# A change to a kernel

A Trainium2 kernel in Tile for eight cores. Each change is traced through the code before it is run; then its result is given, and at the end why.

## The reference

~~~python
import numpy as np
import jax
import jax.numpy as jnp
def _softmax(x, axis=-1):
    return jax.nn.softmax(x, axis=axis)
def _gelu(x):
    return jax.nn.gelu(x, approximate=True)
def _silu(x):
    return jax.nn.silu(x)
def _sigmoid(x):
    return jax.nn.sigmoid(x)
def _layernorm(x, axis=-1, eps=1e-05):
    m = jnp.mean(x, axis=axis, keepdims=True)
    v = jnp.var(x, axis=axis, keepdims=True)
    return (x - m) / jnp.sqrt(v + eps)
def _scatter_add(tgt, idx, src, axis=0):
    return tgt.at[idx].add(src)
def _segment_sum(src, seg, n):
    return jax.ops.segment_sum(src, seg, n)
kernel_name = 'mk_seq_preln_d1_jaxref_r8_d3fe8d'
def setup_float32(seed: int=0):
    np.random.seed(seed)
    _w = jnp.asarray
    def _L0_attn_setup():
        import jax, jax.numpy as jnp
        import numpy as np
        H = 8
        LN_EPS = 1e-05
        key = jax.random.key(0)
        ks = jax.random.split(key, 4)
        B, S, D = (4, 256, 128)
        x = jax.random.normal(ks[0], (B, S, D), dtype=jnp.float32)
        sc = 1.0 / np.sqrt(D)
        Wq = jax.random.normal(ks[1], (D, D), dtype=jnp.float32) * sc
        Wk = jax.random.normal(ks[2], (D, D), dtype=jnp.float32) * sc
        Wv = jax.random.normal(ks[3], (D, D * H), dtype=jnp.float32) * sc
        return {'x': x, 'Wq': Wq, 'bq': jnp.zeros((D,), jnp.float32), 'Wk': Wk, 'bk': jnp.zeros((D,), jnp.float32), 'Wv': Wv, 'bv': jnp.zeros((D * H,), jnp.float32), 'gamma': jnp.ones((D,), jnp.float32), 'beta': jnp.zeros((D,), jnp.float32)}
    _L0_attn_in = _L0_attn_setup()
    def _L0_ffn_setup():
        import jax, jax.numpy as jnp
        import numpy as np
        NUM_EXPERTS = 8
        TOP_K = 2
        D_MODEL = 128
        D_HID = 512
        BATCH, SEQ = (2, 256)
        key = jax.random.key(0)
        ks = jax.random.split(key, 5)
        s = 0.02
        return {'x': jax.random.normal(ks[0], (BATCH, SEQ, D_MODEL), dtype=jnp.float32), 'Wg': jax.random.normal(ks[1], (D_MODEL, NUM_EXPERTS), dtype=jnp.float32) * s, 'bg': jnp.zeros((NUM_EXPERTS,), dtype=jnp.float32), 'W0': jax.random.normal(ks[2], (NUM_EXPERTS, D_MODEL, D_HID), dtype=jnp.float32) * s, 'b0': jnp.zeros((NUM_EXPERTS, D_HID), dtype=jnp.float32), 'W1': jax.random.normal(ks[3], (NUM_EXPERTS, D_MODEL, D_HID), dtype=jnp.float32) * s, 'b1': jnp.zeros((NUM_EXPERTS, D_HID), dtype=jnp.float32), 'W2': jax.random.normal(ks[4], (NUM_EXPERTS, D_HID, D_MODEL), dtype=jnp.float32) * s, 'b2': jnp.zeros((NUM_EXPERTS, D_MODEL), dtype=jnp.float32)}
    _L0_ffn_in = _L0_ffn_setup()
    _d = {'L0_attn_x': _L0_attn_in['x'], 'L0_attn_Wq': _L0_attn_in['Wq'], 'L0_attn_bq': _L0_attn_in['bq'], 'L0_attn_Wk': _L0_attn_in['Wk'], 'L0_attn_bk': _L0_attn_in['bk'], 'L0_attn_Wv': _L0_attn_in['Wv'], 'L0_attn_bv': _L0_attn_in['bv'], 'L0_attn_gamma': _L0_attn_in['gamma'], 'L0_attn_beta': _L0_attn_in['beta'], 'L0_ffn_Wg': _L0_ffn_in['Wg'], 'L0_ffn_bg': _L0_ffn_in['bg'], 'L0_ffn_W0': _L0_ffn_in['W0'], 'L0_ffn_b0': _L0_ffn_in['b0'], 'L0_ffn_W1': _L0_ffn_in['W1'], 'L0_ffn_b1': _L0_ffn_in['b1'], 'L0_ffn_W2': _L0_ffn_in['W2'], 'L0_ffn_b2': _L0_ffn_in['b2']}
    _x0 = _d['L0_attn_x']
    _d['L0_attn_x'] = jax.random.normal(jax.random.fold_in(jax.random.key(0), 1), (2, 2048, 128), dtype=_x0.dtype)
    del _x0
    return _d
def reference_float32(L0_attn_x, L0_attn_Wq, L0_attn_bq, L0_attn_Wk, L0_attn_bk, L0_attn_Wv, L0_attn_bv, L0_attn_gamma, L0_attn_beta, L0_ffn_Wg, L0_ffn_bg, L0_ffn_W0, L0_ffn_b0, L0_ffn_W1, L0_ffn_b1, L0_ffn_W2, L0_ffn_b2):
    def _L0_attn_ref(x, Wq, bq, Wk, bk, Wv, bv, gamma, beta):
        import jax, jax.numpy as jnp
        import numpy as np
        H = 8
        LN_EPS = 1e-05
        B, S, D = x.shape
        dk = D // H
        mu = jnp.mean(x, axis=-1, keepdims=True)
        var = jnp.mean(jnp.square(x - mu), axis=-1, keepdims=True)
        xn = (x - mu) * jax.lax.rsqrt(var + LN_EPS) * gamma + beta
        q = (xn @ Wq + bq).reshape(B, S, H, dk).transpose(0, 2, 1, 3)
        k = (xn @ Wk + bk).reshape(B, S, H, dk).transpose(0, 2, 1, 3)
        v = (xn @ Wv + bv).reshape(B, S, H, D).transpose(0, 2, 1, 3)
        scores = jnp.einsum('bhsd,bhtd->bhst', q, k) / jnp.sqrt(jnp.asarray(dk, x.dtype))
        p = jax.nn.softmax(scores, axis=-1)
        att = jnp.einsum('bhst,bhtd->bhsd', p, v)
        out = att.reshape(S, B, D, H).sum(axis=-1).reshape(B, S, D)
        return out
    def _L0_ffn_ref(x, Wg, bg, W0, b0, W1, b1, W2, b2):
        import jax, jax.numpy as jnp
        import numpy as np
        NUM_EXPERTS = 8
        TOP_K = 2
        D_MODEL = 128
        D_HID = 512
        BATCH, SEQ = (2, 256)
        n, s, d = x.shape
        gate_logits = x @ Wg + bg
        top_vals, top_idx = jax.lax.top_k(gate_logits, TOP_K)
        w = jax.nn.softmax(top_vals, axis=-1)
        combine = jnp.sum(jax.nn.one_hot(top_idx, NUM_EXPERTS, dtype=x.dtype) * w[..., None], axis=-2)
        xf = x.reshape(n * s, d)
        h = jnp.einsum('td,edh->eth', xf, W0) + b0[:, None, :]
        g = jax.nn.silu(jnp.einsum('td,edh->eth', xf, W1) + b1[:, None, :])
        y = jnp.einsum('eth,ehd->etd', h * g, W2) + b2[:, None, :]
        out = jnp.einsum('te,etd->td', combine.reshape(n * s, NUM_EXPERTS), y)
        return out.reshape(n, s, d)
    x = L0_attn_x
    x = x + _L0_attn_ref(_layernorm(x, axis=-1), L0_attn_Wq, L0_attn_bq, L0_attn_Wk, L0_attn_bk, L0_attn_Wv, L0_attn_bv, L0_attn_gamma, L0_attn_beta)
    x = x + _L0_ffn_ref(_layernorm(x, axis=-1), L0_ffn_Wg, L0_ffn_bg, L0_ffn_W0, L0_ffn_b0, L0_ffn_W1, L0_ffn_b1, L0_ffn_W2, L0_ffn_b2)
    return x
_drawn_inputs = setup_float32
def setup_float32(seed=0):
    import zlib
    import numpy as np
    out = dict(_drawn_inputs(seed))
    spreads = {'L0_attn_bq': (0.0, 0.1),
     'L0_attn_bk': (0.0, 2.0),
     'L0_attn_bv': (0.0, 0.1),
     'L0_attn_gamma': (1.0, 0.2),
     'L0_attn_beta': (0.0, 0.1),
     'L0_ffn_bg': (0.0, 0.1),
     'L0_ffn_b0': (0.0, 0.8),
     'L0_ffn_b1': (0.0, 0.8),
     'L0_ffn_b2': (0.0, 0.493)}
    factors = {'L0_ffn_W0': 6.904, 'L0_ffn_W1': 6.964, 'L0_ffn_W2': 6.312}
    for name, (base, spread) in spreads.items():
        noise = np.random.default_rng([zlib.crc32(name.encode()), seed]).standard_normal(out[name].shape)
        drawn = base * np.exp(spread * noise) if base else spread * noise
        out[name] = jnp.asarray(drawn.astype(out[name].dtype))
    for name, factor in factors.items():
        out[name] = (out[name] * factor).astype(out[name].dtype)
    return out
def setup_inputs():
    return {k: jnp.asarray(v).astype(jnp.bfloat16) for k, v in setup_float32(0).items()}
def reference(**inputs):
    out = reference_float32(**{k: v.astype(jnp.float32) for k, v in inputs.items()})
    return jax.tree.map(lambda v: v.astype(jnp.bfloat16), out)
~~~

## The kernel

This version passes the check below. Lines that stand in the diff are not repeated here, as marked.

~~~python
import concourse.bass as bass
import concourse.tile as tile
from concourse import mybir
from concourse.masks import make_identity
F32 = mybir.dt.float32
BF16 = mybir.dt.bfloat16
F16 = mybir.dt.float16
U32 = mybir.dt.uint32
AF = mybir.ActivationFunctionType
OP = mybir.AluOpType
AX = mybir.AxisListType
EPS = 1e-5
SHIFT = 7.0
def input_shard_spec():
    hp = ("core_b", "hbm")
    return {
        "L0_attn_x": ("core_a", None, None),
        "L0_attn_Wq": (None, hp),
        "L0_attn_bq": (hp,),
        "L0_attn_Wk": (None, hp),
        "L0_attn_bk": (hp,),
        "L0_attn_Wv": (None, hp),
        "L0_attn_bv": (hp,),
    }
def kernel(tc, ins, outs):
    nc = tc.nc
    x = ins["L0_attn_x"]
    out = outs[0]
    pe, dve, act, pool, sp = nc.tensor, nc.vector, nc.scalar, nc.gpsimd, nc.sync
    import contextlib
    with contextlib.ExitStack() as st:
        cst = st.enter_context(tc.sbuf_pool(name="cst", bufs=1))
        wrk = st.enter_context(tc.sbuf_pool(name="wrk", bufs=2))
        ppool = st.enter_context(tc.sbuf_pool(name="pp", bufs=3))
        psS = st.enter_context(tc.psum_pool(name="psS", bufs=2))
# ... lines 36 to 59 stand in the diff
        w1b = cst.tile([128, 8, 512], BF16, name="w1b")
        w0b = cst.tile([128, 8, 512], BF16, name="w0b")
        W0, W1, W2 = ins["L0_ffn_W0"], ins["L0_ffn_W1"], ins["L0_ffn_W2"]
        wg = cst.tile([128, 8], BF16, name="wg")
        wgb = cst.tile([128, 8], BF16, name="wgb")
        b2 = cst.tile([8, 128], BF16, name="b2")
        sp.dma_start(out=w1s[0:127], in_=W1[:, 0:127, :].rearrange("e d h -> d e h"))
        sp.dma_start(out=w1b[0:127], in_=W1[:, 127:128, :].rearrange("e o h -> o e h").broadcast_to([127, 8, 512]))
        sp.dma_start(out=w0s[0:127], in_=W0[:, 0:127, :].rearrange("e d h -> d e h"))
# ... lines 69 to 167 stand in the diff
            for n in ns:
                dve.bn_stats(stt_[:, n, :], xt[:, n, :])
            for n in ns:
                dve.bn_aggr(mv[:, n, :], stt_[:, n, :])
# ... lines 172 to 247 stand in the diff
            dve.reciprocal(rec[:], pv[:, :, 16])
# ... lines 249 to 255 stand in the diff
            dve.bn_aggr(m2[:], bs[:])
            ve = wrk.tile([128, 1], F32, name="ve")
# ... lines 258 to 274 stand in the diff
            lgs = wrk.tile([128, 8], F32, name="lgs")
            dve.tensor_copy(lgs[:], lg[:])
# ... lines 277 to 312 stand in the diff
                g = psP.tile([128, 512], F32, name="g", tag="g")[:]
                h = psP.tile([128, 512], F32, name="h", tag="h")[:]
# ... lines 315 to 322 stand in the diff
                    hc = wrk.tile([128, 512], BF16, name="hc")
                    act.copy(hc[:], h)
                    dve.tensor_tensor(uu[:], sl[:], hc[:], OP.mult)
                else:
                    dve.tensor_tensor(uu[:], sl[:], h, OP.mult)
            else:
                t = wrk.tile([128, 512], F32, name="t")
                act.activation(t[:], g, AF.Tanh, scale=0.5)
                s = wrk.tile([128, 512], F32, name="s")
                dve.scalar_tensor_tensor(s[:], t[:], 1.0, g, OP.add, OP.mult)
                dve.tensor_tensor(uu[:], s[:], h, OP.mult)
            d[("u", e)] = uu
        def ffn_down(un, e):
            d = ST[un]
            uu = d.pop(("u", e))
            y = psP.tile([128, 128], F32, name="yt", tag="y")
            for j in range(4):
                pe.matmul(y[:], uu[:, j * 128 : j * 128 + 128], w2s[:, e, j, :], start=(j == 0), stop=(j == 3))
            acc = d["x1"]
            if e == 7:
                acc = cst.tile([128, 128], BF16, name=f"res{un}")
                d["res"] = acc
            dve.scalar_tensor_tensor(acc[:], y[:], d["cc"][:, e : e + 1], d["x1"][:], OP.mult, OP.add)
        outr = out[:, :, :].rearrange("b s d -> (b s) d").rearrange("(r h p u) d -> h u p r d", r=8, h=2, u=2)
        def send(un):
            hl, u = un // 2, un % 2
            res = ST[un]["res"]
            ev = cst.tile([128, 8, 128], BF16, name=f"ev{un}")
            with tc.collective(replica_groups=[list(range(8))], shared_outs=[ev[:]], sems=1) as cc:
                (recv,) = cc.sems
# ... lines 353 to 418 stand in the diff
~~~

## The check

Each version is built for the chip and then run in the instruction-level simulator with its race detector on. The run must end, and the outputs must be finite and agree with the reference within bounds. A version can fail by a data race, a semaphore race, a deadlock, NaN or inf, wrong values, a read of memory that it has not written, or a refusal by the build. The simulator fills memory that was never written with NaN and refuses most reads of bytes that still belong to an earlier tile. Tile gives a tile its slot at its first write; tiles of one tag take their slots in the order in which the code first writes them, while other ready work may be reordered; a deadlock over slots is found when the kernel is built.

## Change 1, to the kernel above

~~~diff
--- before.py
+++ after.py
@@ -36,24 +36,29 @@
         psP = st.enter_context(tc.psum_pool(name="psP", bufs=1))
         xt = cst.tile([128, 16, 128], BF16, name="xt")
         xsrc = x[0].rearrange("(p n) d -> p n d", n=16)
-        wqkv = cst.tile([128, 2, 32], BF16, name="wqkv")
+        wr = cst.tile([128, 3, 32], BF16, name="wr")
         wv = cst.tile([128, 256], BF16, name="wv")
         gb = cst.tile([128, 2], BF16, name="gb")
-        brow = cst.tile([1, 32 + 256], BF16, name="brow")
+        bqp = cst.tile([1, 2, 32], BF16, name="bqp")
+        bvr = cst.tile([1, 256], BF16, name="bvr")
         xr = cst.tile([128, 2, 2, 128], BF16, name="xr")
+        dve.memset(wr[:], 0.0)
+        dve.memset(bqp[:], 0.0)
         sp.dma_start(out=xt[:, 0:4, :], in_=xsrc[:, 0:4, :])
-        act.dma_start(out=wqkv[:, 0, :], in_=ins["L0_attn_Wk"][:, :])
-        pool.dma_start(out=gb[:, 0:1], in_=ins["L0_attn_gamma"][:].rearrange("(p o) -> p o", o=1))
-        sp.dma_start(out=wqkv[:, 1, :], in_=ins["L0_attn_Wq"][:, :])
-        pool.dma_start(out=gb[:, 1:2], in_=ins["L0_attn_beta"][:].rearrange("(p o) -> p o", o=1))
-        sp.dma_start(out=brow[:, 0:32], in_=ins["L0_attn_bq"][:].rearrange("(o c) -> o c", o=1))
+        act.dma_start(out=wr[:, 0, :], in_=ins["L0_attn_Wk"][:, :])
+        with nc.allow_non_contiguous_dma("padded heads"):
+            for h in range(2):
+                act.dma_start(out=wr[:, 1 + h, h * 16 : h * 16 + 16], in_=ins["L0_attn_Wq"][:, h * 16 : h * 16 + 16])
+        sp.dma_start(out=gb[:, 0:1], in_=ins["L0_attn_gamma"][:].rearrange("(p o) -> p o", o=1))
         sp.dma_start(out=xt[:, 4:8, :], in_=xsrc[:, 4:8, :])
-        sp.dma_start(out=brow[:, 32:288], in_=ins["L0_attn_bv"][:].rearrange("(o c) -> o c", o=1))
+        sp.dma_start(out=gb[:, 1:2], in_=ins["L0_attn_beta"][:].rearrange("(p o) -> p o", o=1))
+        for h in range(2):
+            sp.dma_start(out=bqp[:, h, h * 16 : h * 16 + 16], in_=ins["L0_attn_bq"][h * 16 : h * 16 + 16].rearrange("(o c) -> o c", o=1))
         sp.dma_start(out=wv[:], in_=ins["L0_attn_Wv"][:, :])
         sp.dma_start(out=xt[:, 8:16, :], in_=xsrc[:, 8:16, :])
+        sp.dma_start(out=bvr[:], in_=ins["L0_attn_bv"][:].rearrange("(o c) -> o c", o=1))
         pid = sp.partition_id()
         xrows = x[0][bass.ds((pid % 4) * 512, 512), :]
-        sp.dma_start(out=xr[:], in_=xrows.rearrange("(h p u) d -> p h u d", h=2, u=2))
         w1s = cst.tile([128, 8, 512], BF16, name="w1s")
         w0s = cst.tile([128, 8, 512], BF16, name="w0s")
         w2s = cst.tile([128, 8, 4, 128], BF16, name="w2s")
@@ -69,99 +74,100 @@
         sp.dma_start(out=w0b[0:127], in_=W0[:, 127:128, :].rearrange("e o h -> o e h").broadcast_to([127, 8, 512]))
         sp.dma_start(out=w1s[127:128, :, :], in_=ins["L0_ffn_b1"][:, :].unsqueeze(0))
         sp.dma_start(out=w0s[127:128, :, :], in_=ins["L0_ffn_b0"][:, :].unsqueeze(0))
+        sp.dma_start(out=xr[:], in_=xrows.rearrange("(h p u) d -> p h u d", h=2, u=2))
         sp.dma_start(out=wg[0:127], in_=ins["L0_ffn_Wg"][0:127, :])
+        sp.dma_start(out=wgb[0:127], in_=ins["L0_ffn_Wg"][127:128, :].broadcast_to([127, 8]))
         sp.dma_start(out=wg[127:128], in_=ins["L0_ffn_bg"][:].unsqueeze(0))
         sp.dma_start(out=b2[:], in_=ins["L0_ffn_b2"][:, :])
         sp.dma_start(out=w2s[:], in_=W2[:, :, :].rearrange("e (j p) d -> p e j d", p=128))
+        scr = cst.tile([128, 1], F32, name="scr")
         zz = cst.tile([128, 512], BF16, name="zz")
-        dve.memset(zz[:], 0.0)
-        scr = cst.tile([128, 1], F32, name="scr")
+        idb = cst.tile([128, 128], BF16, name="idb")
+        idf = cst.tile([128, 128], F32, name="idf")
+        amat = cst.tile([128, 128], F32, name="amat")
+        gw = cst.tile([128, 128], F32, name="gw")
+        wvf = cst.tile([128, 32], F32, name="wvf")
+        bvs = cst.tile([1, 32], F32, name="bvs")
+        ones1 = cst.tile([1, 128], F32, name="ones1")
+        oneb = cst.tile([1, 1], BF16, name="oneb")
+        mhalf = cst.tile([128, 8], F32, name="mhalf")
+        ebase = cst.tile([128, 1], F32, name="ebase")
+        vall = cst.tile([128, 16, 2, 17], F16, name="vall")
+        iota = cst.tile([128, 8], F32, name="iota")
+        kT = cst.tile([128, 2048], BF16, name="kT")
+        qT = [cst.tile([128, 2048], BF16, name=f"qT{h}") for h in range(2)]
+        xff = [cst.tile([128, 128], F32, name=f"xff{u}") for u in range(4)]
+        dve.memset(idb[:], 0.0)
+        pool.affine_select(out=idb[:], in_=idb[:], compare_op=OP.not_equal, fill=1.0, base=0, pattern=[[-1, 128]], channel_multiplier=1)
         dve.memset(scr[:], 1.0)
         act.activation(scr[:], scr[:], AF.Sqrt)
-        for _ in range(14):
-            wm = psP.tile([128, 512], F32, name="wm", tag="y")
-            pe.matmul(wm[:], zz[:, 0:128], zz[:], start=True, stop=True)
-        idb = cst.tile([128, 128], BF16, name="idb")
-        idf = cst.tile([128, 128], F32, name="idf")
-        make_identity(nc, idf[:])
-        dve.tensor_copy(idb[:], idf[:])
-        amat = cst.tile([128, 128], F32, name="amat")
-        dve.tensor_scalar(amat[:], idf[:], idf[:, 127:128], None, OP.subtract)
-        wx = cst.tile([128, 416], F32, name="wx")
-        dve.memset(wx[:], 0.0)
-        bmat = cst.tile([128, 128], F32, name="bmat")
-        pool.memset(bmat[:], 0.0)
-        e127 = cst.tile([1, 128], F32, name="e127")
-        pool.memset(e127[:], 0.0)
-        pool.memset(e127[:, 127:128], 1.0)
-        mhalf = cst.tile([128, 8], F32, name="mhalf")
+        dve.memset(zz[:], 0.0)
+        for j in range(6):
+            wm = psP.tile([128, 512], F32, name="wm", tag=("y", "h")[j % 2])
+            for _ in range(2):
+                pe.matmul(wm[:], zz[:, 0:128], zz[:], start=True, stop=True)
+        dve.memset(kT[96:128, :], 1.0)
+        dve.memset(qT[0][96:128, 0:1024], -4.0 * SHIFT / 32.0)
+        dve.tensor_copy(idf[:], idb[:])
+        dve.tensor_scalar(amat[:], idf[:], 1.0 / 128.0, None, OP.subtract)
+        pool.memset(oneb[:], 1.0)
+        pool.memset(ones1[:], 1.0)
         pool.memset(mhalf[:], -0.5)
-        vall = cst.tile([128, 16, 2, 17], F16, name="vall")
-        pool.memset(vall[:], 1.0)
-        iota = cst.tile([128, 8], F32, name="iota")
-        for e in range(8):
-            pool.memset(iota[:, e : e + 1], float(e))
-        xff = [cst.tile([128, 128], F32, name=f"xff{u}") for u in range(4)]
-        for u in range(4):
-            pool.memset(xff[u][:], 1.0)
-        kT = cst.tile([128, 2048], BF16, name="kT")
-        qT = [cst.tile([128, 2048], BF16, name=f"qT{h}") for h in range(2)]
-        pool.memset(kT[96:128, :], 1.0)
-        pool.memset(qT[0][96:128, :], -4.0 * SHIFT / 32.0)
-        pool.memset(qT[1][96:128, :], -4.0 * SHIFT / 32.0)
+        pool.memset(ebase[:], 2.718281828459045)
+        pool.memset(vall[:, 0:8], 1.0)
         pool.memset(wgb[:], 0.0)
-        wraw = cst.tile([128, 96], F32, name="wraw")
-        gw = cst.tile([128, 96], F32, name="gw")
-        bsum = cst.tile([1, 64], F32, name="bsum")
-        wxh = cst.tile([128, 416], BF16, name="wxh")
-        wxl = cst.tile([128, 416], BF16, name="wxl")
         gbf = cst.tile([128, 2], F32, name="gbf")
-        wps = psP.tile([128, 96], F32, name="wps", tag="pv")
-        def prep_w():
-            dve.tensor_copy(gbf[:], gb[:])
-            dve.tensor_copy(wraw[:, 0:64], wqkv[:].rearrange("p a c -> p (a c)"))
-            dve.tensor_reduce(wraw[:, 64:96], wv[:].rearrange("p (c k) -> p c k", k=8), AX.X, OP.add)
-            dve.tensor_copy(bmat[:, 127:128], gbf[:, 1:2])
-            dve.tensor_scalar(gw[:], wraw[:], gbf[:, 0:1], None, OP.mult)
-            pool.tensor_copy(bsum[:, 0:32], brow[:, 0:32])
-            dve.tensor_reduce(bsum[:, 32:64], brow[:, 32:288].rearrange("p (c k) -> p c k", k=8), AX.X, OP.add)
-            pe.matmul(wps[:], amat[:], gw[:], start=True, stop=False)
-            pe.matmul(wps[:, 32:96], bmat[:], wraw[:, 32:96], start=False, stop=False)
-            pe.matmul(wps[:, 32:96], e127[:], bsum[:], start=False, stop=True)
-            act.copy(wx[:, 0:96].rearrange("p (r c) -> p r c", r=3), wps[:, 0:32].unsqueeze(1).broadcast_to([128, 3, 32]))
-            for h in range(2):
-                o = 128 + h * 128
-                act.copy(
-                    wx[:, o : o + 96].rearrange("p (r c) -> p r c", r=3)[:, :, h * 16 : h * 16 + 16],
-                    wps[:, 32 + h * 16 : 48 + h * 16].unsqueeze(1).broadcast_to([128, 3, 16]),
-                )
-            act.copy(wx[:, 384:416], wps[:, 64:96])
-            dve.tensor_copy(wxh[:], wx[:])
-            dve.tensor_tensor(wxl[:], wx[:], wxh[:], OP.subtract)
-        xnh = cst.tile([128, 16, 128], BF16, name="xnh")
-        xnl = cst.tile([128, 16, 128], BF16, name="xnl")
-        xf = cst.tile([128, 16, 128], F32, name="xf")
-        xTh = cst.tile([128, 2048], BF16, name="xTh")
-        xTl = cst.tile([128, 2048], BF16, name="xTl")
+        wh = cst.tile([128, 3, 96], BF16, name="wh")
+        wvh = cst.tile([128, 32], BF16, name="wvh")
+        wvl = cst.tile([128, 32], BF16, name="wvl")
+        wr3 = cst.tile([128, 2, 96], BF16, name="wr3")
+        bq3 = cst.tile([1, 2, 96], BF16, name="bq3")
+        wl = cst.tile([128, 3, 96], BF16, name="wl")
+        qb = cst.tile([128, 2], F32, name="qb")
+        bvb = cst.tile([128, 32], F32, name="bvb")
+        xrb = cst.tile([128, 2, 2, 128], F32, name="xrb")
+        xT = cst.tile([128, 2048], BF16, name="xT")
+        Rb = cst.tile([96, 2048], F32, name="Rb")
         stt_ = cst.tile([128, 16, 6], F32, name="bnst")
         mv = cst.tile([128, 16, 2], F32, name="mv")
         vv = cst.tile([128, 16], F32, name="vv")
         rr = cst.tile([128, 16], F32, name="rr")
-        def proj(dst, wo, c, late=False):
-            sl = slice(c * 512, c * 512 + 512)
-            if late:
-                ps = psP.tile([128, 512], F32, name="ps", tag="h")
-            else:
-                ps = psS.tile([128, 1024], F32, name="S", tag="S")
-            pe.matmul(ps[:, 0:512], wxh[:, wo : wo + 128], xTh[:, sl], start=True, stop=False)
-            pe.matmul(ps[:, 0:512], wxl[:, wo : wo + 128], xTh[:, sl], start=False, stop=False)
-            pe.matmul(ps[:, 0:512], wxh[:, wo : wo + 128], xTl[:, sl], start=False, stop=True)
-            if late:
-                dve.tensor_copy(dst[0:96, sl], ps[0:96, 0:512])
-            else:
-                act.copy(dst[0:96, sl], ps[0:96, 0:512])
-            lo = slice(64, 96) if wo == 0 else slice(32, 64)
-            dve.tensor_tensor(dst[lo, sl], ps[lo, 0:512], dst[lo, sl], OP.subtract)
+        wps = {}
+        def prep_w1():
+            dve.tensor_copy(gbf[:], gb[:])
+            dve.tensor_scalar(gw[:, 0:96], wr[:].rearrange("p a c -> p (a c)"), gbf[:, 0:1], None, OP.mult)
+            wps["k"] = psP.tile([128, 128], F32, name="wps", tag="pv")
+            pe.matmul(wps["k"][:, 0:96], amat[:], gw[:, 0:96], start=True, stop=True)
+            rep = wps["k"][:, 0:96].rearrange("p (a c) -> p a c", a=3).unsqueeze(2).broadcast_to([128, 3, 3, 32])
+            act.copy(wh[:].rearrange("p a (r c) -> p a r c", r=3), rep)
+            dve.tensor_tensor(wl[:].rearrange("p a (r c) -> p a r c", r=3), rep, wh[:].rearrange("p a (r c) -> p a r c", r=3), OP.subtract)
+        def prep_qb():
+            dve.tensor_copy(wr3[:].rearrange("p a (r c) -> p a r c", r=3), wr[:, 1:3, :].unsqueeze(2).broadcast_to([128, 2, 3, 32]))
+            dve.tensor_copy(bq3[:].rearrange("p a (r c) -> p a r c", r=3), bqp[:].unsqueeze(2).broadcast_to([1, 2, 3, 32]))
+            t = psP.tile([128, 2], F32, name="qbp", tag="y")
+            for h in range(2):
+                pe.matmul(t[0:96, h : h + 1], wr3[:, h, :], gb[:, 1:2],
+                          start=(h == 0), stop=False, skip_group_check=True)
+                pe.matmul(t[0:96, h : h + 1], bq3[:, h, :], oneb[:],
+                          start=False, stop=(h == 1), skip_group_check=True)
+            dve.tensor_copy(qb[0:96, :], t[0:96, :])
+        def prep_v():
+            dve.tensor_reduce(wvf[:], wv[:].rearrange("p (c k) -> p c k", k=8), AX.X, OP.add)
+            dve.tensor_scalar(gw[:, 96:128], wvf[:], gbf[:, 0:1], None, OP.mult)
+            t = psP.tile([128, 32], F32, name="wvp", tag="pv")
+            pe.matmul(t[:], amat[:], gw[:, 96:128], start=True, stop=True)
+            dve.tensor_copy(wvh[:], t[:])
+            dve.tensor_tensor(wvl[:], t[:], wvh[:], OP.subtract)
+        def prep_bv():
+            dve.tensor_reduce(bvs[:], bvr[:].rearrange("p (c k) -> p c k", k=8), AX.X, OP.add)
+            t = psP.tile([128, 32], F32, name="bvp", tag="y")
+            pe.matmul(t[:], gbf[:, 1:2].broadcast_to([128, 128]), wvf[:], start=True, stop=False)
+            pe.matmul(t[:], ones1[:], bvs[:], start=False, stop=True)
+            dve.tensor_copy(bvb[:], t[:])
+            for h in range(2):
+                dve.tensor_tensor(
+                    xrb[:, h].rearrange("p u (a b) -> p (u a) b", b=16), xr[:, h].rearrange("p u (a b) -> p (u a) b", b=16),
+                    bvb[:, h * 16 : h * 16 + 16].unsqueeze(1).broadcast_to([128, 16, 16]), OP.add)
         def stats(c):
             ns = range(4 * c, 4 * c + 4)
             cs = slice(4 * c, 4 * c + 4)
@@ -172,76 +178,99 @@
             dve.tensor_scalar(vv[:, cs], mv[:, cs, 1], 1.0 + EPS, EPS * EPS, OP.mult, OP.add)
             if c < 2:
                 act.activation(vv[:, cs], vv[:, cs], AF.Sqrt)
-                dve.reciprocal(rr[:, cs], vv[:, cs])
             else:
                 pool.tensor_tensor(rr[:, cs], vv[:, cs], mhalf[:, 0:4], OP.pow)
-        def norm(c):
+        def rstd(c):
+            cs = slice(4 * c, 4 * c + 4)
+            dve.reciprocal(rr[:, cs], vv[:, cs])
+        def trans(c, eng):
+            th = psP.tile([128, 512], BF16, name="th", tag="g")
+            for k in range(4):
+                pe.transpose(th[:, k * 128 : k * 128 + 128], xt[:, 4 * c + k, :], idb[:])
+            eng(xT[:, c * 512 : c * 512 + 512], th[:])
+        def rbc(c, eng):
+            rp = psP.tile([128, 512], F32, name="rp", tag="h")
+            for k in range(4):
+                n = 4 * c + k
+                pe.transpose(rp[0:96, k * 128 : k * 128 + 128], rr[:, n : n + 1].broadcast_to([128, 96]), idf[:])
+            eng(Rb[:, c * 512 : c * 512 + 512], rp[0:96, :])
+        def proj_mm(j, c, ps):
+            sl = slice(c * 512, c * 512 + 512)
+            pe.matmul(ps[0:96, :], wh[:, j, :], xT[:, sl], start=True, stop=False)
+            pe.matmul(ps[0:96, :], wl[:, j, :], xT[:, sl], start=False, stop=True)
+        def proj_tmp(c, ps):
+            tmp = wrk.tile([96, 512], F32, name="ptmp", tag="ptmp", bufs=3)
+            dve.tensor_tensor(tmp[:], ps[0:96, :], Rb[:, c * 512 : c * 512 + 512], OP.mult)
+            return tmp
+        def proj_hi(j, c, tmp, eng):
+            sl = slice(c * 512, c * 512 + 512)
+            if j == 0:
+                (act.copy if eng is act else eng.tensor_copy)(kT[0:96, sl], tmp[:])
+            elif eng is act:
+                act.activation(qT[j - 1][0:96, sl], tmp[:], AF.Identity, bias=qb[0:96, j - 1 : j])
+            else:
+                eng.tensor_scalar(qT[j - 1][0:96, sl], tmp[:], qb[0:96, j - 1 : j], None, OP.add)
+        def proj_lo(j, c, tmp, eng):
+            sl = slice(c * 512, c * 512 + 512)
+            if j == 0:
+                eng.tensor_tensor(kT[64:96, sl], tmp[64:96, :], kT[64:96, sl], OP.subtract)
+            else:
+                dst = qT[j - 1][32:64, sl]
+                eng.scalar_tensor_tensor(dst, tmp[32:64, :], qb[32:64, j - 1 : j], dst, OP.add, OP.subtract)
+        def proj_all(j, c, tag, hi, lo):
+            ps = psP.tile([128, 512], F32, name="pj", tag=tag)
+            proj_mm(j, c, ps)
+            tmp = proj_tmp(c, ps)
+            proj_hi(j, c, tmp, hi)
+            proj_lo(j, c, tmp, lo)
+        def vproj(c, tag):
             ns = range(4 * c, 4 * c + 4)
             cs = slice(4 * c, 4 * c + 4)
-            for n in ns:
-                dve.tensor_scalar(xf[:, n, :], xt[:, n, :], mv[:, n, 0:1], rr[:, n : n + 1], OP.subtract, OP.mult)
-            dve.memset(xf[:, cs, 127:128], 1.0)
-            dve.tensor_copy(xnh[:, cs, :], xf[:, cs, :])
-            (dve if c == 0 else pool).tensor_tensor(xnl[:, cs, :], xf[:, cs, :], xnh[:, cs, :], OP.subtract)
-            th = psP.tile([128, 512], BF16, name="th", tag="g")
-            tl = psP.tile([128, 512], BF16, name="tl", tag="h")
-            for k, n in enumerate(ns):
-                pe.transpose(th[:, k * 128 : k * 128 + 128], xnh[:, n, :], idb[:])
-            act.copy(xTh[:, c * 512 : c * 512 + 512], th[:])
-            for k, n in enumerate(ns):
-                last = pe.transpose(tl[:, k * 128 : k * 128 + 128], xnl[:, n, :], idb[:])
-            if c < 1:
-                dve.tensor_copy(xTl[:, c * 512 : c * 512 + 512], tl[:])
-            else:
-                act.copy(xTl[:, c * 512 : c * 512 + 512], tl[:])
-        def vproj(c):
-            ns = range(4 * c, 4 * c + 4)
-            cs = slice(4 * c, 4 * c + 4)
-            vp = psP.tile([128, 4, 32], F32, name="vp", tag="y")
+            vp = psP.tile([128, 4, 32], F32, name="vp", tag=tag)
             for k, n in enumerate(ns):
                 tsl = slice(n * 128, n * 128 + 128)
-                pe.matmul(vp[:, k, :], xTh[:, tsl], wxh[:, 384:416], start=(k == 0), stop=False, skip_group_check=True)
-                pe.matmul(vp[:, k, :], xTh[:, tsl], wxl[:, 384:416], start=False, stop=False, skip_group_check=True)
-                pe.matmul(vp[:, k, :], xTl[:, tsl], wxh[:, 384:416], start=False, stop=(k == 3), skip_group_check=True)
-            dve.tensor_copy(vall[:, cs, :, 0:16], vp[:].rearrange("p k (h c) -> p k h c", h=2))
+                pe.matmul(vp[:, k, :], xT[:, tsl], wvh[:], start=(k == 0), stop=False, skip_group_check=True)
+                pe.matmul(vp[:, k, :], xT[:, tsl], wvl[:], start=False, stop=(k == 3), skip_group_check=True)
+            dve.tensor_tensor(vall[:, cs, :, 0:16], vp[:].rearrange("p k (h c) -> p k h c", h=2),
+                              rr[:, cs].unsqueeze(2).unsqueeze(3).broadcast_to([128, 4, 2, 16]), OP.mult)
         wgf = cst.tile([128, 8], F32, name="wgf")
         b2f = cst.tile([8, 128], F32, name="b2f")
         b2g = cst.tile([8, 128], F32, name="b2g")
-        def prep_experts():
-            sp.dma_start(out=wgb[0:127], in_=ins["L0_ffn_Wg"][127:128, :].broadcast_to([127, 8]))
-            for e in range(8):
-                for ws, wb in ((w1s, w1b), (w0s, w0b)):
-                    pool.tensor_tensor(ws[0:127, e, :], ws[0:127, e, :], wb[0:127, e, :], OP.subtract)
-                if e == 0:
-                    pool.tensor_tensor(wgf[:], wg[:], wgb[:], OP.subtract)
-                    pool.tensor_scalar(b2f[:], b2[:], 2.0, None, OP.mult)
-                    pool.tensor_copy(b2g[:], b2[:])
+        def prep_expert(e):
+            for ws, wb in ((w1s, w1b), (w0s, w0b)):
+                pool.tensor_tensor(ws[0:127, e, :], ws[0:127, e, :], wb[0:127, e, :], OP.subtract)
+        def prep_gate():
+            pool.tensor_tensor(wgf[:], wg[:], wgb[:], OP.subtract)
+            pool.tensor_scalar(b2f[:], b2[:], 2.0, None, OP.mult)
+            pool.tensor_copy(b2g[:], b2[:])
         P_ = {}
-        def step_qk(un, i, half=None):
+        S_ = {}
+        PV = {}
+        ST = {}
+        def qk(un, st):
             hl, u = un // 2, un % 2
             s = psS.tile([128, 1024], F32, name="S", tag="S")
-            cols = range(2) if half is None else (half,)
-            w = 512 * len(cols)
-            for k, c in enumerate(cols):
+            for k, (i, c) in enumerate(st):
                 o = u * 1024 + c * 512
                 pe.matmul(s[:, k * 512 : k * 512 + 512], kT[:, i * 128 : i * 128 + 128], qT[hl][:, o : o + 512], start=True, stop=True)
+            S_[(un, tuple(st))] = s
+        def ex(un, st):
+            s = S_.pop((un, tuple(st)))
             p = ppool.tile([128, 1024], F16, name="p", tag="p")
-            act.activation(p[:, 0:w], s[:, 0:w], AF.Exp, scale=0.25)
-            P_[(un, i, half)] = p
-        PV = {}
-        def step_pv(un, i, half=None):
+            act.activation(p[:], s[:], AF.Exp, scale=0.25)
+            P_[(un, tuple(st))] = p
+        def pvs(un, st, stop=False):
             hl = un // 2
             first = un not in PV
             if first:
                 PV[un] = psP.tile([128, 8, 17], F32, name="pvt", tag="pv")
             pv = PV[un]
-            p = P_.pop((un, i, half))
-            for k in range(8 if half is None else 4):
-                s8 = k + (4 * half if half is not None else 0)
-                pe.matmul(pv[:, s8, :], p[:, k * 128 : k * 128 + 128], vall[:, i, hl, :],
-                          start=(first and k == 0), stop=(i == 15), skip_group_check=True)
-        ST = {}
-        def ffn_pre(un):
+            p = P_.pop((un, tuple(st)))
+            for k, (i, c) in enumerate(st):
+                for m in range(4):
+                    pe.matmul(pv[:, c * 4 + m, :], p[:, k * 512 + m * 128 : k * 512 + m * 128 + 128], vall[:, i, hl, :],
+                              start=(first and k == 0 and m == 0), stop=stop, skip_group_check=True)
+        def pre_a(un):
             hl, u = un // 2, un % 2
             pv = PV.pop(un)
             rec = wrk.tile([128, 8], F32, name="rec")
@@ -249,7 +278,7 @@
             x1 = wrk.tile([128, 128], F32, name="x1")
             x1v = x1[:].rearrange("p (a b) -> p a b", a=8)
             dve.tensor_tensor(x1v, pv[:, :, 0:16], rec[:].unsqueeze(2).broadcast_to([128, 8, 16]), OP.mult)
-            dve.tensor_tensor(x1[:], x1[:], xr[:, hl, u, :], OP.add)
+            dve.tensor_tensor(x1[:], x1[:], xrb[:, hl, u, :], OP.add)
             bs = wrk.tile([128, 6], F32, name="bs")
             m2 = wrk.tile([128, 2], F32, name="m2")
             dve.bn_stats(bs[:], x1[:])
@@ -258,17 +287,19 @@
             dve.tensor_scalar(ve[:], m2[:, 1:2], EPS, None, OP.add)
             rs = wrk.tile([128, 1], F32, name="rs")
             pool.tensor_tensor(rs[:], ve[:], mhalf[:, 0:1], OP.pow)
+            ST[un] = dict(x1=x1, m2=m2, rs=rs)
+        def pre_b(un):
+            d = ST[un]
             xn = xff[un]
-            dve.tensor_scalar(xn[:], x1[:], m2[:, 0:1], rs[:], OP.subtract, OP.mult)
-            dve.memset(xn[:, 127:128], 1.0)
+            dve.tensor_scalar(xn[:, 0:127], d["x1"][:, 0:127], d["m2"][:, 0:1], d["rs"][:], OP.subtract, OP.mult)
             tp = psP.tile([128, 128], F32, name="tp", tag="y")
             pe.transpose(tp[:], xn[:], idf[:])
             xTb = wrk.tile([128, 128], BF16, name="xTb")
             xTf = wrk.tile([128, 128], F32, name="xTf")
             dve.tensor_copy(xTb[:], tp[:])
             dve.tensor_copy(xTf[:], tp[:])
-            ST[un] = dict(x1=x1, xTb=xTb, xTf=xTf)
-        def ffn_gate(un):
+            d["xTb"], d["xTf"] = xTb, xTf
+        def gate_a(un):
             d = ST[un]
             lg = psP.tile([128, 8], F32, name="lg", tag="y")
             pe.matmul(lg[:], d["xTf"][:], wgf[:], start=True, stop=True)
@@ -277,36 +308,41 @@
             m8 = wrk.tile([128, 8], F32, name="m8")
             i8 = wrk.tile([128, 8], U32, name="i8")
             dve.max(m8[:], lgs[:])
+            df = wrk.tile([128, 1], F32, name="df")
+            dve.tensor_tensor(df[:], m8[:, 1:2], m8[:, 0:1], OP.subtract)
+            e_ = wrk.tile([128, 1], F32, name="ex")
+            pool.tensor_tensor(e_[:], ebase[:], df[:], OP.pow)
             dve.max_index(i8[:], m8[:], lgs[:])
             idx = wrk.tile([128, 2], F32, name="idx")
             dve.tensor_copy(idx[:], i8[:, 0:2])
-            df = wrk.tile([128, 1], F32, name="df")
-            dve.tensor_tensor(df[:], m8[:, 1:2], m8[:, 0:1], OP.subtract)
-            ex = wrk.tile([128, 1], F32, name="ex")
-            act.activation(ex[:], df[:], AF.Exp)
+            d["ex"], d["idx"] = e_, idx
+        def gate_b(un):
+            d = ST[un]
+            e_, idx = d["ex"], d["idx"]
             sm = wrk.tile([128, 1], F32, name="sm")
-            dve.tensor_scalar(sm[:], ex[:], 1.0, 2.0 if un < 3 else 1.0, OP.add, OP.mult)
+            dve.tensor_scalar(sm[:], e_[:], 1.0, 2.0 if un < 3 else 1.0, OP.add, OP.mult)
             w1 = wrk.tile([128, 1], F32, name="w1")
             dve.reciprocal(w1[:], sm[:])
             w2 = wrk.tile([128, 1], F32, name="w2")
-            dve.tensor_tensor(w2[:], w1[:], ex[:], OP.mult)
+            dve.tensor_tensor(w2[:], w1[:], e_[:], OP.mult)
             c1 = wrk.tile([128, 8], F32, name="c1")
             cc = wrk.tile([128, 8], F32, name="cc")
             dve.tensor_scalar(c1[:], iota[:], idx[:, 0:1], w1[:], OP.is_equal, OP.mult)
             dve.tensor_scalar(cc[:], iota[:], idx[:, 1:2], w2[:], OP.is_equal, OP.mult)
             dve.tensor_tensor(cc[:], cc[:], c1[:], OP.add)
+            d["cc"] = cc
+        def gate_c(un):
+            d = ST[un]
             ct = psP.tile([8, 128], F32, name="ct", tag="y")
-            pe.transpose(ct[:], cc[:], idf[:])
+            pe.transpose(ct[:], d["cc"][:], idf[:])
             cts = wrk.tile([8, 128], F32, name="cts")
             dve.tensor_copy(cts[:], ct[:])
             bp = psP.tile([128, 128], F32, name="bp", tag="y")
             pe.matmul(bp[:], cts[:], (b2f if un < 3 else b2g)[:], start=True, stop=True)
             dve.tensor_tensor(d["x1"][:], d["x1"][:], bp[:], OP.add)
-            d["cc"] = cc
         def ffn_up(un, e):
             d = ST[un]
-            last = un == 3
-            if last:
+            if un == 3:
                 gh = psS.tile([128, 1024], F32, name="S", tag="S")
                 g, h = gh[:, 0:512], gh[:, 512:1024]
             else:
@@ -315,8 +351,12 @@
             for ps, w in ((g, w1s), (h, w0s)):
                 for j in range(4):
                     pe.matmul(ps[:, j * 128 : j * 128 + 128], w[:, e, j * 128 : j * 128 + 128], d["xTb"][:], start=(j == 0), stop=(j == 3), skip_group_check=True)
+            d[("gh", e)] = (g, h)
+        def ffn_nl(un, e):
+            d = ST[un]
+            g, h = d.pop(("gh", e))
             uu = wrk.tile([128, 512], BF16, name="uu")
-            if last:
+            if un == 3:
                 sl = wrk.tile([128, 512], BF16, name="sl")
                 act.activation(sl[:], g, AF.Silu)
                 if e % 2 == 1:
@@ -353,66 +393,145 @@
                 cc.remote_dma_broadcast_einops(ev[:], res[:], remote_sem=recv, repeat="R p f -> S p R f")
                 cc.wait_inc(recv, 16, acquire=[ev[:]])
             sp.dma_start(out=outr[hl, u], in_=ev[:])
-        def ffn_piece(un, i):
-            if i == 1:
-                ffn_pre(un)
-            elif i == 2:
-                ffn_gate(un)
-            if i >= 2 and i < 10:
-                ffn_up(un, i - 2)
-            if i >= 3 and i < 11:
-                ffn_down(un, i - 3)
-            if i == 11:
-                send(un)
+        ET = mybir.EngineType
+        st.enter_context(tc.manual_schedule(engines={ET.PE, ET.Activation, ET.DVE, ET.Pool}))
+        acp, dcp = act.copy, dve.tensor_copy
         stats(0)
-        prep_w()
+        trans(0, acp)
+        prep_w1()
+        prep_qb()
+        rstd(0)
+        rbc(0, acp)
+        s0 = psS.tile([128, 1024], F32, name="S", tag="S")
+        proj_mm(0, 0, s0[:, 0:512])
+        proj_mm(1, 0, s0[:, 512:1024])
+        tk = proj_tmp(0, s0[:, 0:512])
+        tq = proj_tmp(0, s0[:, 512:1024])
+        proj_hi(1, 0, tq, act)
+        proj_hi(0, 0, tk, act)
+        proj_lo(1, 0, tq, dve)
+        proj_lo(0, 0, tk, pool)
+        trans(1, acp)
         stats(1)
-        norm(0)
-        proj(kT, 0, 0)
-        proj(qT[0], 128, 0)
-        norm(1)
-        vproj(0)
-        for i in range(4):
-            step_qk(0, i, 0)
-        proj(kT, 0, 1)
-        proj(qT[0], 128, 1)
-        for i in range(4):
-            step_pv(0, i, 0)
+        rstd(1)
+        act.activation(scr[:], scr[:], AF.Exp)
+        A = [[(0, 0), (1, 0)], [(2, 0), (3, 0)], [(0, 1), (1, 1)], [(2, 1), (3, 1)]]
+        F = [[(i, 0), (i, 1)] for i in range(16)]
+        qk(0, A[0])
+        qk(0, A[1])
+        ex(0, A[0])
+        rbc(1, acp)
+        prep_v()
+        ps1 = psP.tile([128, 512], F32, name="pj", tag="y")
+        proj_mm(1, 1, ps1)
+        tq = proj_tmp(1, ps1)
+        proj_hi(1, 1, tq, dve)
+        proj_lo(1, 1, tq, dve)
+        ex(0, A[1])
+        qk(0, A[2])
+        vproj(0, "y")
+        qk(0, A[3])
+        ex(0, A[2])
+        proj_all(0, 1, "h", dve, pool)
+        pvs(0, A[0])
+        pvs(0, A[1])
+        trans(2, acp)
         stats(2)
-        norm(2)
-        vproj(1)
-        for i in range(4):
-            step_qk(0, i, 1)
-            step_pv(0, i, 1)
-        proj(kT, 0, 2)
+        ex(0, A[3])
+        qk(0, F[4])
+        rbc(2, acp)
+        vproj(1, "y")
+        pvs(0, A[2])
+        pvs(0, A[3])
+        qk(0, F[5])
+        ex(0, F[4])
+        pool.memset(vall[:, 8:16], 1.0)
+        proj_all(0, 2, "h", dve, pool)
+        trans(3, dcp)
         stats(3)
-        step_qk(0, 4)
-        norm(3)
-        prep_experts()
-        for i in range(5, 8):
-            step_qk(0, i)
-            step_pv(0, i - 1)
-        vproj(2)
-        proj(kT, 0, 3, late=True)
+        pvs(0, F[4])
+        qk(0, F[6])
+        ex(0, F[5])
+        rbc(3, dcp)
+        vproj(2, "y")
+        pvs(0, F[5])
+        qk(0, F[7])
+        ex(0, F[6])
+        proj_all(0, 3, "h", dve, pool)
+        pvs(0, F[6])
+        dve.memset(qT[0][96:128, 1024:2048], -4.0 * SHIFT / 32.0)
+        dve.memset(qT[1][96:128, :], -4.0 * SHIFT / 32.0)
+        for u in range(4):
+            pool.memset(xff[u][:, 127:128], 1.0)
+        for e in range(8):
+            pool.memset(iota[:, e : e + 1], float(e))
+        prep_gate()
+        extra = {8: lambda: vproj(3, "y"), 9: lambda: proj_all(1, 2, "g", dve, dve), 10: lambda: proj_all(1, 3, "h", dve, dve),
+                 11: prep_bv, 12: lambda: proj_all(2, 0, "g", dve, dve), 13: lambda: proj_all(2, 1, "h", dve, dve)}
         for i in range(8, 16):
-            step_qk(0, i)
-            step_pv(0, i - 1)
-            if i == 9:
-                vproj(3)
-            if i == 10:
-                proj(qT[0], 128, 2, late=True)
-            if i == 11:
-                proj(qT[0], 128, 3, late=True)
-        for un in range(1, 4):
-            for i in range(16):
-                step_qk(un, i)
-                if i > 0:
-                    step_pv(un, i - 1)
-                else:
-                    step_pv(un - 1, 15)
-                ffn_piece(un - 1, i)
-                if un == 1 and i in (11, 12, 13, 14):
-                    proj(qT[1], 256, i - 11, late=True)
-        step_pv(3, 15)
-        for i in range(16):
-            ffn_piece(3, i)
+            qk(0, F[i])
+            ex(0, F[i - 1])
+            prep_expert(i - 8) if i < 14 else None
+            pvs(0, F[i - 1])
+            if i in extra:
+                extra[i]()
+        G = [(un, i) for un in range(1, 4) for i in range(16)]
+        ev = {}
+        def at(g, f, *a):
+            ev.setdefault(g, []).append((f, a))
+        for un in range(3):
+            o = 16 * (un + 1)
+            at(o, pre_a, un)
+            at(o + 1, pre_b, un)
+            at(o + 2, gate_a, un)
+            at(o + 3, gate_b, un)
+            at(o + 4, gate_c, un)
+            for e in range(8):
+                at(o + 2 + 2 * e, ffn_up, un, e)
+                at(o + 2 + 2 * e, ffn_nl, un, e)
+                at(o + 4 + 2 * e, ffn_down, un, e)
+            at(o + 19, send, un)
+        at(17, prep_expert, 6)
+        at(19, prep_expert, 7)
+        at(21, lambda: proj_all(3 - 1, 2, "y", dve, dve))
+        at(23, lambda: proj_all(3 - 1, 3, "y", dve, dve))
+        def run(evs, kinds):
+            for f, a in evs:
+                if f in kinds:
+                    f(*a)
+        seq = [(0, F[15])] + [(un, F[i]) for un, i in G]
+        qk(*seq[1])
+        for k in range(48):
+            g = 16 + k
+            evs = ev.get(g, [])
+            ex(*seq[k])
+            pvs(*seq[k], stop=(seq[k][1] is F[15]))
+            for f, a in evs:
+                if f in (pre_a, ffn_up, ffn_nl):
+                    f(*a)
+            if k + 2 < len(seq):
+                qk(*seq[k + 2])
+            for f, a in evs:
+                if f not in (pre_a, ffn_up, ffn_nl):
+                    f(*a)
+        ex(*seq[48])
+        pvs(*seq[48], stop=True)
+        pre_a(3)
+        for g in range(64, 68):
+            for f, a in ev.get(g, []):
+                f(*a)
+            if g == 64:
+                pre_b(3)
+        ffn_up(3, 0)
+        gate_a(3)
+        ffn_up(3, 1)
+        ffn_nl(3, 0)
+        gate_b(3)
+        gate_c(3)
+        for e in range(8):
+            ffn_down(3, e)
+            if e + 1 < 8:
+                ffn_nl(3, e + 1)
+            if e + 2 < 8:
+                ffn_up(3, e + 2)
+        send(3)
~~~

### Trace

1. The hunks, in order.
 - Hunk 1: `wqkv`/`brow` become `wr` [128,3,32], `bqp` [1,2,32] and `bvr`, with two DVE memsets. The `xr` load moves later.
 - Hunk 2: a load of `wgb[0:127]` is added beside the other gate loads. Constants move. The hi/lo copies of normalised x give way to raw `xT`, `Rb`, `wh`, `wl`, `qb`, `bvb` and `xrb`. PSUM tags y, h, g, pv and S are reused.
 - Hunk 3: `norm` is replaced by `rstd`, `trans`, `rbc` and the `proj_*` helpers. `prep_experts`, with its `wgb` DMA, splits into `prep_expert` and `prep_gate`. The attention steps become `qk`/`ex`/`pvs`.
 - Hunks 4 to 7: `ffn_pre` and `ffn_gate` are split, the gate's exp goes to Pool `pow`, and `ffn_up` is split into up and nl.
 - Hunk 8: `manual_schedule` over PE, Activation, DVE and Pool, with a hand-written order.

2. Padded weights. `dve.memset(wr[:], 0.0)` precedes the loads into `wr`, so the uncovered 16-column parts of slots 1 and 2 are zero. `bqp` is likewise zeroed first. `wh` repeats each 32-column group three times: rows 0:32, 32:64 and 64:96. For k, rows 64:96 become the remainder (`tmp - kT`). For q, rows 32:64 become the remainder through `(tmp + qb) - dst`. The dot product is then qhi·khi + qlo·khi + qhi·klo, plus 32 × 1.0 × (-28/32) = -28, which the scale 0.25 turns into -7. This keeps the shift of the earlier version.

3. Is the mean handled now that x is not normalised before the transpose? `amat` is I - 1/128 in every entry, so `wps["k"]` is the centred, gamma-scaled weight. The row factor arrives through `Rb`: column n*128+p holds `rr[p, n]`, the same order as `trans` gives `xT`. Beta and bq reach q through `qb`. A k bias adds a value constant over t, which softmax removes, and the old `wps[:, 0:32]` had none either. The v bias moves into `xrb`, legitimate because the softmax weights sum to 1. The arithmetic holds.

4. PSUM bits in `prep_qb`. Column 0 opens with start=True; column 1 starts with start=False. The Trainium skill's PSUM page says `first_mm` clears the bits of the whole bank over the written quadrants, so column 1's first matmul overwrites and its second adds. The same argument covers `pvs`: only k=0, m=0 of the first call starts. A[0] fills slots 0 to 3, and A[2] meets clear bits at slots 4 to 7. `vproj` has the same form.

5. Can the slots deadlock under the fixed order?
 - S, two slots: s0, A0, A1 (s0's slot, whose readers `proj_tmp` come earlier), then A2 after `ex(0, A[0])` and A3 after `ex(0, A[1])`. In the middle, `qk(0, F[8])` takes F6's slot, whose `ex` was written just before the loop. In the long loop `qk(*seq[k + 2])` follows `ex(*seq[k])`. At the end `ffn_up(3, e + 2)` follows `ffn_nl(3, e)`.
 - p, three slots: A0, A1 and A2 are held, then `pvs` frees A0 before `ex(0, A[3])`.
 - pv: `wps`, `wvp`, then PV[0]. `pre_a(0)` at g=16 reads it before `pvs` of unit 1 at g=17. Units 2 and 3 repeat that at 32 and 48.
 - y, h and g tiles are each written and read inside one helper, or in an adjacent up/nl pair.
 - uu, two slots: nl(e+1) at g=o+4+2e, then down(e) in the second group, then nl(e+2). At g=34, uu(0,7) and uu(1,0) are the two live ones.
 No tile is used after a successor of its tag is first written, so no cycle appears.

6. First reads against writers. kT block 4 (F[4]) follows `proj_all(0, 1, ...)`; block 8 follows `proj_all(0, 2, ...)`; block 12 follows `proj_all(0, 3, ...)`. `vall[:, 8:16]` is set to 1.0 before `vproj(2)`. `qT[0][96:128, 1024:2048]` is set before unit 1 begins. qT[1] chunks 2 and 3 are written at g=21 and 23; unit 3 starts much later. `xff` has column 127 from Pool and columns 0:127 from `pre_b`, so the transpose reads a full tile.

7. The gate weights. The moved load is `sp.dma_start(out=wgb[0:127], in_=ins["L0_ffn_Wg"][127:128, :].broadcast_to([127, 8]))`, now written near the top. Does anything write those bytes again before `prep_gate` reads them? Yes: `pool.memset(wgb[:], 0.0)` stands further down, unchanged. In the old code the DMA sat inside `prep_experts`, after that memset, which only gave partition 127 its zero. That later DMA is removed, and no other write of `wgb` is printed.
 The order is now DMA, then memset over all 128 partitions. Tile orders two overlapping writes as the code writes them, so there is no race: the memset waits for the load and then erases it.

8. The effect. `wgf = wg - wgb` becomes `wg` itself. `xn` carries 1.0 in column 127 in place of the real component, and `wg[127]` holds bg. The subtraction of Wg[127] from the other 127 rows was what restored xn_127·Wg[127], since the normalised row sums to zero. That term is now missing from every logit.
 Size: Wg has spread 0.02 and xn_127 is about 1, so a logit is off by about 0.02 and the difference of two by about 0.03. Logits spread about 0.02·√128 = 0.23, with bg adding 0.1. Gaps between the second and third of eight experts are of order 0.1, so a noticeable share of tokens, perhaps a tenth, takes a different second expert. Others get slightly shifted weights.
 The expert weights are scaled by 6 to 7: h and g are of order 1.7, and y is of order 3 per element. A swapped expert at a weight near one half moves an output row by order 1 or 2. The result stays finite.

9. Is the erased load hidden elsewhere? `prep_expert` uses `w1b` and `w0b`, which have no memset. `b2f`/`b2g` do not touch `wgb`. All three lower units and the last use the one `wgf` in `gate_a`. Every unit is affected.

10. Remaining operands. `ebase ** df` on Pool equals exp(df), all in SBUF. `scalar_tensor_tensor` on [32:64] has its three inputs starting at partition 32, and the k remainder's inputs start at 64, so start quadrants agree. The transpose in `rbc` is fp32 to fp32 with a zero-step input. The large weight tiles total 40 KiB per partition and the new tiles are smaller, far from 208 KiB. The internals of `manual_schedule` are not printed.

11. Weighing. Slots, bits and first reads hold on the printed lines. The certain fault is the `wgb` memset after its load: it builds, runs and ends with finite numbers, but routing goes wrong for some tokens. The remaining doubt is whether the bounds tolerate such rows; order-1 errors in many rows should exceed them. The forecast is wrong values.

Verdict before the run: it gives wrong values (chance of passing: 6 in 100).

### Result

The version gave wrong values.

~~~text
AssertionError: relative error 2.858584e-01 > 2e-2
assert 0.2858584151511166 < 0.02
~~~

## Trying a fix

Step 7 found this fault: `pool.memset(wgb[:], 0.0)` follows the moved load and erases it, so `wgf` loses the subtraction of Wg[127]. Wrong expert choices and weights then explain the reported relative error of 0.2858584 against the bound 0.02. The zeroing must come before the load.

~~~diff
--- before.py
+++ after.py
@@ -77,4 +77,5 @@
         sp.dma_start(out=xr[:], in_=xrows.rearrange("(h p u) d -> p h u d", h=2, u=2))
         sp.dma_start(out=wg[0:127], in_=ins["L0_ffn_Wg"][0:127, :])
+        pool.memset(wgb[:], 0.0)
         sp.dma_start(out=wgb[0:127], in_=ins["L0_ffn_Wg"][127:128, :].broadcast_to([127, 8]))
         sp.dma_start(out=wg[127:128], in_=ins["L0_ffn_bg"][:].unsqueeze(0))
@@ -116,5 +117,4 @@
         pool.memset(ebase[:], 2.718281828459045)
         pool.memset(vall[:, 0:8], 1.0)
-        pool.memset(wgb[:], 0.0)
         gbf = cst.tile([128, 2], F32, name="gbf")
         wh = cst.tile([128, 3, 96], BF16, name="wh")
~~~

The memset now zeroes all 128 partitions first, and the load overwrites 0:127, so partition 127 keeps its zero and `wg[127]` keeps bg. The load waits for one small Pool write that depends on nothing, so no cycle and no extra space arise. The other zeroed tiles, `wr` and `bqp`, are already cleared before their loads. The remaining risk is a second numeric fault in the rewritten projections, though their arithmetic holds on the printed lines. Chance of passing: 91 in 100.

The patched version passed the check.

The pass confirms that zeroing `wgb` before its load removes the error and that no second fault shows in the check; the patched version was not run on a chip. It cures the fault and keeps the moved load and the rest of the change. The load now waits for one early Pool write. No other printed memset follows a load into the same tile: those of `wr` and `bqp` come first.

## Why change 1 failed

The deciding rule is program order of overlapping writes, taken from the code and from Tile's dependency tracking: the later write waits for the earlier one and wins, so no race arises. Before the change the same memset was harmless, because the load in `prep_experts` came after it and the memset only gave partition 127 its zero. A chip would run the same ordered writes and give wrong values too (not run).

The trace in hindsight. Step 7 decided it, by asking who writes `wgb` after its moved load, and step 8 followed the loss to the logits. Step 5 has a false phrase: y, h and g tiles are "each written and read inside one helper, or in an adjacent up/nl pair". `ps1`, tag "y", is written by `proj_mm(1, 1, ps1)` and read by `proj_tmp(1, ps1)` in the main sequence; its read still precedes `vproj(0, "y")`. The six `wm` tiles, tags "y" and "h", are written and never read, so they hold no slot past their matmuls. Step 5's closing claim, that no tile is used after a successor of its tag is first written, is also false as worded: `qk(0, A[1])` first writes an S tile before `ex(0, A[0])` reads the one before it. It holds for the successor that takes the same slot, and that is what rules out the cycle. Step 8's share of swapped experts and its size of y are estimates, and no run prints them. The result settles the doubt about the bounds. The patched version passes with the slots, PSUM bits and hand-written order otherwise unchanged, so those checks held in the build and the simulator.

To carry over. When a load is moved to an earlier place, look for a memset of the same tile that it used to follow: if the memset stays behind and covers the loaded bytes, it erases the load in program order and no race is reported.
